# A change to a kernel

A Trainium2 kernel in raw Bass. Each change is traced through the code before it is run; then its result is given, and at the end why.

## The inputs

From the reference program:

~~~python
kernel_name = 'mk_vit_tower_postln_d1_tok_img256_r4_e53fb5'
~~~

The reference program's inputs, by name, type and shape:

~~~text
x: float32 [4, 64, 56, 56]
L0_tok_W1: float32 [576, 64]
L0_tok_b1: float32 [64]
L0_tok_W2: float32 [64, 576]
L0_tok_b2: float32 [576]
L0_tok_W3: float32 [576, 64]
L0_tok_b3: float32 [64]
L0_attn_edge_index: int32 [2, 16384]
L0_attn_edge_attr: float32 [16384, 3]
L0_attn_Wq: float32 [64, 64]
L0_attn_bq: float32 [64]
L0_attn_Wk: float32 [64, 64]
L0_attn_bk: float32 [64]
L0_attn_Wv: float32 [64, 64]
L0_attn_bv: float32 [64]
L0_attn_Wo: float32 [64, 64]
L0_attn_bo: float32 [64]
L0_attn_We: float32 [3, 8]
L0_attn_be: float32 [8]
L0_ffn_gate_w: float32 [64, 16]
L0_ffn_gate_b: float32 [16]
L0_ffn_w1: float32 [16, 64, 128]
L0_ffn_b1: float32 [16, 128]
L0_ffn_w2: float32 [16, 128, 64]
L0_ffn_b2: float32 [16, 64]
L0_ffn_gamma: float32 [64]
L0_ffn_beta: float32 [64]
~~~

## The kernel

This version passes the check below. Parts that the changes do not touch are left out, as marked.

~~~python
from contextlib import ExitStack
import numpy as np
import concourse.bass as bass
from concourse import mybir
ALU = mybir.AluOpType
ACT = mybir.ActivationFunctionType
AX = mybir.AxisListType
F32 = mybir.dt.float32
BF16 = mybir.dt.bfloat16
I32 = mybir.dt.int32
U32 = mybir.dt.uint32
B, C, HW, K = 4, 64, 56, 3
# ... lines 13 to 18 left out
CH = 8 * HW
NCH = N // CH
TM = CH // 4
# ... lines 22 to 37 left out
        self.eng, self.sem, self.base, self.n = eng, sem, 0, 0
# ... lines 39 to 44 left out
class Core:
    def __init__(self, nc, io, out, ctx):
# ... lines 47 to 68 left out
        self.d_qk = scratch("qk_parts", [3, 2, B * C, N], BF16)
# ... lines 70 to 73 left out
def setup_phase(k):
    nc, io = k.nc, k.io
    with ExitStack() as ctx:
        def sb(name, shape, dt):
            return ctx.enter_context(nc.sbuf_tensor(name, shape, dt))
        def sem(name):
            return ctx.enter_context(nc.semaphore(name))
# ... lines 81 to 130 left out
        with nc.Block() as block:
            @block.sync
            def _(sp):
# ... lines 134 to 139 left out
                def load(dst, src):
                    n_load[0] += 16
                    sp.dma_start(dst, src).then_inc(loaded, 16)
# ... lines 143 to 170 left out
            def _(pool):
                nc.gpsimd.memset(zero[:], 0.0).then_inc(zeroed, 1)
                pool.wait_ge(indexed, 1)
                for t in range(KT):
                    nc.gpsimd.indirect_dma_start(
                        attr[:, t, :], None, io["L0_attn_edge_attr"],
                        bass.IndirectOffsetOnAxis(ap=edge[:, t:t + 1], axis=0)).then_inc(gathered, 16)
                pool.wait_ge(bmax_own, 1)
                nc.gpsimd.partition_all_reduce(gmax[:], bmax[:], P, bass.bass_isa.ReduceOp.max).then_inc(bmax_all, 1)
# ... lines 180 to 215 left out
                                    ps[g % 2][:, 0:n * W].bitcast(I32), 16, 0xFF80,
                                    ALU.logical_shift_right, ALU.bitwise_and).then_inc(taken, 1)
                dve.wait_ge(taken, NB)
                step(v.tensor_tensor(keyf, keyi[:], index[:].unsqueeze(2).to_broadcast([P, EC, W]), ALU.add))
                step(v.tensor_reduce(best[:], keyf.rearrange("p c (h r) -> p h c r", r=2), AX.XY, ALU.max))
                step(v.tensor_scalar(has[:], best[:], float(KEY_BASE), None, ALU.is_ge))
                v.tensor_scalar(edge[:], best[:], float(-KEY_BASE), 0.0, ALU.add, ALU.max).then_inc(indexed, 1)
                dve.wait_ge(loaded, n_load[0])
                for s, t in enumerate(TAPS_LO):
                    step(v.tensor_copy(k.w2[:, s, 0:C], w2raw[:, t::K * K]))
                    step(v.tensor_scalar(k.b2[0:C, s:s + 1], b2raw[0:C, t:t + 1], 0.5, None, ALU.mult))
                for s, t in enumerate(TAPS_HI):
                    step(v.tensor_copy(k.w2[:, s, C:P], w2raw[:, t::K * K]))
                    step(v.tensor_scalar(k.b2[C:P, s:s + 1], b2raw[C:P, t:t + 1], 0.5, None, ALU.mult))
                step(v.memset(k.w1[C:P, NSLOT - 1, :], 0.0))
                step(v.memset(k.w2[:, NSLOT - 1, C:P], 0.0))
                step(v.memset(k.w3[C:P, NSLOT - 1, :], 0.0))
                step(v.memset(k.b2[C:P, NSLOT - 1:NSLOT], 0.0))
                step(v.tensor_scalar(k.w3[:], k.w3[:], 0.5, None, ALU.mult))
                step(v.tensor_scalar(k.wqk[C:P, 0:C], k.wqk[C:P, 0:C], float(HD) ** -0.5, None, ALU.mult))
                step(v.tensor_scalar(k.bqk[0:C, :], k.bqk[0:C, :], float(HD) ** -0.5, None, ALU.mult))
                step(v.tensor_copy(k.ident_bf[:], k.ident[:]))
                dve.wait_ge(gathered, 16 * KT)
                for a in range(3):
                    w = we[:, a * H:a * H + H].unsqueeze(1).to_broadcast([P, KT, H])
                    x = attr[:, :, a:a + 1].to_broadcast([P, KT, H])
                    step(v.tensor_tensor((term if a else bias)[:], x, w, ALU.mult))
                    if a:
                        step(v.tensor_tensor(bias[:], bias[:], term[:], ALU.add))
                step(v.tensor_tensor(bias[:], bias[:], be[:].unsqueeze(1).to_broadcast([P, KT, H]), ALU.add))
                step(v.tensor_tensor(bias[:], bias[:], has[:].unsqueeze(2).to_broadcast([P, KT, H]), ALU.mult))
                step(v.tensor_copy(masked[:], bias[:]))
                step(v.memset(masked[TAIL:P, KT - 1, :], -3.0e38))
                v.tensor_reduce(bmax[:], masked[:].rearrange("p t h -> p h t"), AX.X, ALU.max).then_inc(bmax_own, 1)
                dve.wait_ge(bmax_all, 1)
                step(v.tensor_tensor(bias[:], bias[:], gmax[:].unsqueeze(1).to_broadcast([P, KT, H]), ALU.subtract))
                step(v.tensor_copy(parts[:, :, :, 0], bias[:]))
                step(v.tensor_tensor(bias[:], bias[:], parts[:, :, :, 0], ALU.subtract))
                step(v.tensor_copy(parts[:, :, :, 1], bias[:]))
                step(v.tensor_tensor(bias[:], bias[:], parts[:, :, :, 1], ALU.subtract))
                v.tensor_copy(parts[:, :, :, 2], bias[:]).then_inc(split, 1)
                dve.wait_ge(turned, 1)
                for g in range(4):
                    n = min(1024, NP - 1024 * g)
                    step(v.tensor_copy(rows[:, 1024 * g:1024 * g + n], pt[g][0:3 * H, 0:n]))
                v.memset(k.values[:], 0.0).then_inc(rowed, 1)
def tok_phase(k):
    nc, io = k.nc, k.io
    with ExitStack() as ctx:
        def sb(name, shape, dt):
            return ctx.enter_context(nc.sbuf_tensor(name, shape, dt))
        def bank(name):
            return ctx.enter_context(nc.psum_tensor(name, [P, 512], F32))
        def sem(name):
            return ctx.enter_context(nc.semaphore(name))
        raw = sb("image", [P, N], F32)
        pad_row = [sb(f"padded_and_a_row_on{i}", [P, PADW, PADW], F32) for i in range(2)]
        pad_col = [sb(f"padded_and_a_column_on{i}", [P, PADW, PADW], F32) for i in range(2)]
        h1 = sb("hidden", [C, CH], F32)
        th = sb("gate_tanh", [P, 2, CH], F32)
        ts = sb("gated_taps", [P, NSLOT, CH], F32)
        hT = sb("h_chunk", [P, CH], F32)
        hTb = sb("h_image", [P, NP], F32)
        part = sb("qk_parts_chunk", [P, 3, CH], BF16)
        rest = sb("qk_rest", [P, CH], F32)
        amax = sb("qk_abs_max", [P, B * NCH], F32)
        amax_b = sb("qk_abs_max_image", [P, B], F32)
        kmax = sb("k_abs_max", [C, B], F32)
        bound = sb("score_bound", [C, B], F32)
        head_sum = sb("head_sum", [C, C], F32)
        bmx = sb("bound_max", [C, 1], F32)
        bmx_all = sb("bound_max_all", [C, 1], F32)
        p_h1 = bank("p_h1")
        p_s = [bank("p_s0"), bank("p_s1")]
        p_h = bank("p_h")
        p_qk = bank("p_qk")
        p_tm = bank("p_tm")
        p_v = [bank("p_v0"), bank("p_v1")]
        img_in = sem("image_loaded")
        zero_pool = sem("padding_zeroed_pool")
# ... lines 296 to 302 stand in the diff
        th_rdy = sem("tanh_ready")
        ts_rdy = sem("gated_ready")
        h_sum = sem("h_summed")
        h_rdy = sem("h_ready")
        hc_rdy = sem("h_chunk_ready")
        qk_sum = sem("qk_summed")
        hi_rdy = sem("hi_ready")
        r1_rdy = sem("rest_ready")
        mid_rdy = sem("mid_ready")
        lo_rdy = sem("lo_ready")
        stored = sem("qk_stored")
        tm_sum = sem("token_major_summed")
        tm_rdy = sem("token_major_ready")
        v_sum = sem("values_summed")
        v_rdy = sem("values_ready")
        am_rdy = sem("abs_max_of_chunk_ready")
        kmv = sem("k_max_moved")
        bsum = sem("bounds_summed")
        ball = sem("bound_shared")
        bown = sem("abs_max_ready")
        bmul = sem("bound_products_ready")
        bone = sem("bound_of_heads_ready")
        const_in = sem("head_sum_loaded")
        flagged = sem("flag_ready")
        ones = sem("ones_set")
        NV = -(-KT // 8)
        LAST = B * NCH - 1
        PIECES = 4 * NCH
        def window(buf, c, tap):
            ki, kj = tap // K, tap % K
            return buf[:, bass.ds(c * 8 + ki, 8), kj:kj + HW]
        def slot_buf(b, s):
            return (pad_col if s == 3 else pad_row)[b % 2]
        def shifted(b, r, rows):
            at = bass.ds(r + 1, rows)
            return ((pad_row[b % 2][0:C, at, 1:HW + 1], slice(0, C)),
                    (pad_row[b % 2][C:P, bass.ds(r, rows), 1:HW + 1], slice(C, P)),
                    (pad_col[b % 2][0:C, at, 1:HW + 1], slice(0, C)),
                    (pad_col[b % 2][C:P, at, 0:HW], slice(C, P)))
        def image_chunks(eng, b, chunk):
            first = 2 if b == 0 else 1
            for c in range(first):
                chunk(c, c + b * NCH, min(2, c + b * NCH))
            with eng.Fori(first, NCH - 1) as c:
                chunk(c, c + b * NCH, 2)
            chunk(NCH - 1, b * NCH + NCH - 1, 2)
        image = raw[:].rearrange("p (r c) -> p r c", r=HW)
        with nc.Block() as block:
            @block.sync
            def _(sp):
                sp.sem_inc(stored, 1)
                def load(b):
                    for half in range(2):
                        sp.dma_start(raw[half * C:half * C + C, :],
                                     io["x"][b].rearrange("c h w -> c (h w)")).then_inc(img_in, 16)
                load(0)
                sp.dma_start(head_sum[:], io["c_head_sum"]).then_inc(const_in, 16)
                sp.wait_ge(pad_act, 2)
                sp.wait_ge(pad_dve, 2)
# ... lines 362 to 382 stand in the diff
                nc.gpsimd.memset(pad_row[0][:], 0.0).then_inc(zero_pool, 1)
                nc.gpsimd.memset(pad_row[1][:], 0.0).then_inc(zero_pool, 1)
# ... lines 385 to 408 stand in the diff
            def _(pe):
                pe.sem_inc(h_sum, 1)
                pe.sem_inc(s_sum, 1)
                pe.sem_inc(qk_sum, 1)
                pe.sem_inc(tm_sum, 1)
                pe.sem_inc(v_sum, 1)
                mm = nc.tensor.matmul
                def hidden(b, c, s):
                    m = mm(p_h1[0:C, 0:CH], k.w1[:, s, :], window(slot_buf(b, s), c, TAPS_LO[s]),
                           start=(s == 0), stop=(s == NSLOT - 1))
                    if s == NSLOT - 1:
                        m.then_inc(h1_sum, 1)
                def gate(it, s):
                    if s == 0:
                        pe.wait_ge(h1_rdy, it + 2)
                    pe.wait_ge(th_rdy, it * NSLOT + max(0, s - 1) + 1)
                    mm(p_s[s % 2][:, 0:CH], k.w2[:, s, :], h1[:], start=True, stop=True).then_inc(s_sum, 1)
                def mix(it, s):
                    if s == 0:
                        pe.wait_ge(h_rdy, it + 1)
                    pe.wait_ge(ts_rdy, it * NSLOT + s + 2)
                    m = mm(p_h[C:P, 0:CH], k.w3[:, s, :], ts[:, s, :], start=(s == 0), stop=(s == NSLOT - 1))
                    if s == NSLOT - 1:
                        m.then_inc(h_sum, 1)
                def products(it):
                    pe.wait_ge(hc_rdy, it + 1)
                    pe.wait_ge(r1_rdy, it + 1)
                    mm(p_qk[:, 0:CH], k.wqk[C:P, :], hT[C:P, :], start=True, stop=True).then_inc(qk_sum, 1)
                    pe.wait_ge(tm_rdy, it + 1)
                    for j in range(4):
                        m = mm(p_tm[0:TM, j * C:j * C + C], hT[C:P, j * TM:j * TM + TM], k.ident[C:P, C:P],
                               start=True, stop=True)
                    m.then_inc(tm_sum, 1)
                pe.wait_ge(pad_act, 2)
                pe.wait_ge(pad_dve, 2)
                for s in range(NSLOT):
                    hidden(0, 0, s)
                for b in range(B):
                    def chunk(c, it, age):
                        last = isinstance(c, int) and c == NCH - 1
                        gate(it, 0)
                        gate(it, 1)
                        for s in range(NSLOT):
                            if s + 2 < NSLOT:
                                gate(it, s + 2)
                            if not last:
# ... lines 455 to 461 stand in the diff
                            products(it - 1)
                    image_chunks(pe, b, chunk)
                    pe.wait_ge(h_rdy, b * NCH + NCH + 1)
                    for t in range(KT):
                        g = t // 8
                        if t % 8 == 0:
                            pe.wait_ge(v_rdy, b * NV + max(0, g - 1) + 1)
                        m = min(P, N - t * P)
                        i = mm(p_v[g % 2][0:m, (t % 8) * C:(t % 8) * C + C], hTb[C:P, t * P:t * P + m], k.wv[C:P, :],
                               start=True, stop=True)
                        if t % 8 == 7 or t == KT - 1:
                            i.then_inc(v_sum, 1)
                products(LAST)
                pe.wait_ge(bmul, 1)
                pe.wait_ge(const_in, 16)
                mm(p_h1[0:C, 0:B], head_sum[:], bound[:], start=True, stop=True).then_inc(bsum, 1)
            @block.scalar
            def _(act):
                act.sem_inc(h1_rdy, 1)
                act.sem_inc(th_rdy, 1)
                act.sem_inc(h_rdy, 1)
                a = nc.scalar.activation
                act.wait_ge(img_in, 32)
                act.wait_ge(zero_pool, 1)
                for dst, at in shifted(0, 0, HW)[0:2]:
                    a(dst, image[at], ACT.Copy).then_inc(pad_act, 1)
                def take_h(b, c, it):
                    act.wait_ge(h_sum, it + 2)
                    act.wait_ge(qk_sum, it + 1)
                    act.wait_ge(tm_sum, it + 1)
                    act.wait_ge(v_sum, b * NV + 1)
                    a(hT[C:P, :], p_h[C:P, 0:CH], ACT.Identity, bias=k.b3[C:P, :]).then_inc(hc_rdy, 1)
# ... lines 494 to 500 stand in the diff
                    def chunk(c, it, age):
                        act.wait_ge(h1_sum, it + 1)
                        act.wait_ge(s_sum, it * NSLOT + 1)
                        a(h1[:], p_h1[0:C, 0:CH], ACT.Relu, bias=k.b1[:]).then_inc(h1_rdy, 1)
                        if isinstance(c, int) and c == 0:
                            if b:
                                take_h(b - 1, NCH - 1, it - 1)
                        else:
                            take_h(b, c - 1, it - 1)
                        for s in range(NSLOT):
                            act.wait_ge(s_sum, it * NSLOT + s + 2)
# ... lines 512 to 518 stand in the diff
                high_part(LAST - 1)
                high_part(LAST)
            @block.vector
            def _(dve):
                dve.sem_inc(ts_rdy, 1)
                dve.sem_inc(r1_rdy, 1)
                dve.sem_inc(tm_rdy, 1)
                dve.sem_inc(v_rdy, 1)
                dve.sem_inc(am_rdy, 1)
                v = nc.vector
                v.memset(pad_col[0][:], 0.0).then_inc(zero_dve, 1)
                dve.wait_ge(zero_dve, 1)
                dve.wait_ge(img_in, 32)
                for dst, at in shifted(0, 0, HW)[2:4]:
                    v.tensor_copy(dst, image[at]).then_inc(pad_dve, 1)
                v.memset(k.values[:, :, 0:KT - 1, HD], 1.0).then_inc(ones, 1)
                v.memset(k.values[0:TAIL, :, KT - 1, HD], 1.0).then_inc(ones, 1)
                def take_products(it):
                    dve.wait_ge(tm_sum, it + 2)
                    v.tensor_tensor(k.x_tm[:, bass.ds(it * 4, 4), :], p_tm[0:TM, 0:4 * C].rearrange(
                        "p (t c) -> p t c", c=C), k.bo[:].unsqueeze(1).to_broadcast([TM, 4, C]), ALU.add).then_inc(tm_rdy, 1)
                    dve.wait_ge(hi_rdy, it + 1)
# ... lines 541 to 558 stand in the diff
                                dve.wait_ge(h_sum, it + 1)
                            v.scalar_tensor_tensor(
                                out=ts[:, s, :].rearrange("p (r c) -> p r c", r=8),
# ... lines 562 to 569 stand in the diff
                        n = min(8, KT - 8 * g)
                        m = P if n == 8 else TAIL
                        out = k.values[0:m, b * H:b * H + H, 8 * g:8 * g + n, 0:HD]
                        bias = k.bv[0:m, :].rearrange("p (h d) -> p h d", d=HD).unsqueeze(2).to_broadcast([m, H, n, HD])
                        v.tensor_tensor(out, p_v[g % 2][0:m, 0:n * C].rearrange("p (t h d) -> p h t d", h=H, d=HD),
                                        bias, ALU.add).then_inc(v_rdy, 1)
                take_products(LAST - 1)
                take_products(LAST)
                dve.wait_ge(am_rdy, B * NCH + 1)
                v.tensor_reduce(amax_b[:], amax[:].rearrange("p (b c) -> p b c", c=NCH), AX.X,
                                ALU.max).then_inc(bown, 1)
                dve.wait_ge(bown, 1)
                dve.wait_ge(kmv, 16)
                v.tensor_tensor(bound[:], amax_b[0:C, :], kmax[:], ALU.mult).then_inc(bmul, 1)
                dve.wait_ge(bsum, 1)
                v.tensor_reduce(bmx[:], p_h1[0:C, 0:B], AX.X, ALU.max).then_inc(bone, 1)
                dve.wait_ge(ball, 1)
                v.tensor_scalar(k.flag[:], bmx_all[0:1, :], SCORE_LIMIT, None, ALU.is_gt).then_inc(flagged, 1)
                dve.wait_ge(flagged, 1)
class Stage:
    LOADS = 8
    def __init__(self, k, ctx, name, n):
        nc = k.nc
        self.k = k
        self.q = [ctx.enter_context(nc.sbuf_tensor(f"{name}_q{i}", [P, NP], BF16)) for i in range(n)]
        self.kk = [ctx.enter_context(nc.sbuf_tensor(f"{name}_k{i}", [P, NP], BF16)) for i in range(n)]
        self.const_in = ctx.enter_context(nc.semaphore(f"{name}_constants"))
        self.cleared = ctx.enter_context(nc.semaphore(f"{name}_cleared"))
    def clear(self):
        for t in self.q + self.kk:
            self.k.nc.gpsimd.memset(t[:], 0.0).then_inc(self.cleared, 1)
    def constants(self, sp):
        sp.wait_ge(self.cleared, 2 * len(self.q))
        for q, kk in zip(self.q, self.kk):
            sp.dma_start(q[BIAS_ROW:SHIFT_ROW, :], self.k.io["c_ones"]).then_inc(self.const_in, 16)
            sp.dma_start(kk[SHIFT_ROW:SHIFT_ROW + 3, :], self.k.io["c_ones"]).then_inc(self.const_in, 16)
    def load(self, sp, i, bh, sem):
        k = self.k
        r = 3 * HD
        for a in range(3):
            src = k.d_qk[a, 0, bass.ds(bh * HD, HD), :].unsqueeze(0).to_broadcast([3, HD, N])
            sp.dma_start(self.q[i][a * r:a * r + r, 0:N], src).then_inc(sem, 16)
            src = k.d_qk[:, 1, bass.ds(bh * HD, HD), :]
            sp.dma_start(self.kk[i][a * r:a * r + r, 0:N], src).then_inc(sem, 16)
        sp.dma_start(self.kk[i][BIAS_ROW:SHIFT_ROW, 0:N],
                     k.d_bias[bass.ds(bh, 1), :, 0:N].rearrange("o a n -> (o a) n")).then_inc(sem, 16)
        sp.dma_start(self.q[i][SHIFT_ROW:SHIFT_ROW + 3, :],
                     k.d_shift[bass.ds(bh, 1)].rearrange("o a n -> (o a) n")).then_inc(sem, 16)
def maximum_phase(k):
    nc = k.nc
    with ExitStack() as ctx:
        def sem(name):
            return ctx.enter_context(nc.semaphore(name))
        def sb(name, shape, dt):
            return ctx.enter_context(nc.sbuf_tensor(name, shape, dt))
        stage = Stage(k, ctx, "max", 1)
        rowmax = sb("row_max", [P, KT], F32)
        parts = sb("shift_parts_tm", [P, 3, KT], BF16)
        rows = sb("shift_rows", [3 * KT, P], BF16)
        scores = ctx.enter_context(nc.psum_tensor("max_scores", [P, NCH, 512], F32))
        turned = ctx.enter_context(nc.psum_tensor("max_turned", [P, 1024], BF16))
        staged = sem("max_staged")
        scored = sem("max_scored")
        reduced = sem("max_reduced")
        split = sem("max_split")
        flipped = sem("max_flipped")
        rowed = sem("max_rowed")
        stored = sem("max_stored")
        one = sem("max_step")
        with nc.Block() as block:
            @block.gpsimd
            def _(pool):
                stage.clear()
            @block.sync
            def _(sp):
                sp.sem_inc(stored, 1)
                stage.constants(sp)
                sp.wait_ge(stage.const_in, 32)
                need = sp.value_load(k.flag[0:1, 0:1], min_val=0, max_val=1)
                with sp.If(need > 0):
                    with sp.Fori(0, B * H) as bh:
# ... lines 651 to 653 left out
                        sp.dma_start(k.d_shift[bass.ds(bh, 1)].rearrange("o a (t p) -> (o a t) p", p=P),
                                     rows[:]).then_inc(stored, 16)
                    sp.wait_ge(stored, 16 * B * H + 1)
            @block.tensor
            def _(pe):
                pe.wait_ge(stage.const_in, 32)
                need = pe.value_load(k.flag[0:1, 0:1], min_val=0, max_val=1)
                with pe.If(need > 0):
                    with pe.Fori(0, B * H) as bh:
                        with pe.Fori(0, KT) as t:
                            pe.wait_ge(staged, bh * (16 * Stage.LOADS) + 16 * Stage.LOADS)
                            pe.wait_ge(reduced, bh * KT + t + 1)
                            for c in range(NCH):
                                mm = nc.tensor.matmul(scores[:, c, 0:CH], stage.q[0][:, bass.ds(t * P, P)],
# ... lines 668 to 674 left out
            def _(dve):
# ... lines 676 to 681 left out
                with dve.If(need > 0):
                    with dve.Fori(0, B * H) as bh:
                        with dve.Fori(0, KT) as t:
                            dve.wait_ge(scored, bh * KT + t + 1)
                            v.tensor_reduce(rowmax[:, bass.ds(t, 1)], scores[:, :, 0:CH], AX.XY,
# ... lines 687 to 695 left out
                        dve.wait_ge(stored, bh * 16 + 1)
                        dve.wait_ge(flipped, bh + 1)
                        v.tensor_copy(rows[:], turned[0:3 * KT, 0:P]).then_inc(rowed, 1)
def attention_phase(k):
    nc = k.nc
    UNIT = 2
    UNITS = (KT - 1) // UNIT
    AHEAD = 3
    RING = 6
# ... lines 705 to 713 left out
    with ExitStack() as ctx:
        def sem(name):
            return ctx.enter_context(nc.semaphore(name))
# ... lines 717 to 737 left out
        stored = [sem(f"mixed_stored{i}") for i in range(2)]
        tail_clean = sem("tail_slot_zeroed")
        sums_clean = sem("sums_bank_zeroed")
        with nc.Block() as block:
            @block.gpsimd
            def _(pool):
# ... lines 744 to 747 left out
                with pool.Fori(0, PAIRS - 1) as pair:
                    for i in range(2):
                        pool.wait_ge(used, (pair * 2 + i + 1) * (BATCHES * NCH) + SPARE)
                        nc.gpsimd.tensor_copy(vst[i][:], k.values[:, bass.ds(pair * 2 + 2 + i, 1)].rearrange(
                            "p o t d -> p (o t) d")).then_inc(v_staged[i], 1)
            @block.sync
            def _(sp):
                sp.sem_inc(stored[0], 1)
                sp.sem_inc(stored[1], 1)
                def store(i, pair):
                    sp.wait_ge(mx_out, (pair * 2 + i) * NCH + NCH + 1)
                    for g in range(GROUPS):
                        sp.dma_start(k.d_mix[bass.ds(pair * 2 + i, 1), g].rearrange("o r n -> (o r) n"),
                                     mixed[i][32 * g:32 * g + HD + 1, :]).then_inc(stored[i], 16)
# ... lines 762 to 764 left out
                with sp.Fori(0, PAIRS - 1) as pair:
# ... lines 766 to 771 left out
                for i in range(2):
                    sp.wait_ge(stored[i], 16 * GROUPS * PAIRS + 1)
            @block.tensor
            def _(pe):
                mm = nc.tensor.matmul
                def scores(i, c, it, u):
                    pe.wait_ge(e_rdy, it * UNITS + u + 1)
                    for j in range(UNIT):
                        t = u * UNIT + j
                        m = mm(p_sc[u % AHEAD][:, j, 0:CH], stage.kk[i][:, t * P:t * P + P],
                               stage.q[i][:, bass.ds(c * CH, CH)], start=True, stop=True)
                    m.then_inc(s_rdy, 1)
                def tail_scores(i, c, it):
                    pe.wait_ge(te_rdy, it + 1)
                    mm(p_tl[:, 0:CH], stage.kk[i][:, (KT - 1) * P:KT * P], stage.q[i][:, bass.ds(c * CH, CH)],
# ... lines 787 to 799 left out
                def chunk(i, c, bh, ahead):
                    it = bh * NCH + c
                    tail_scores(i, c, it)
                    for u in range(UNITS):
                        if u + AHEAD < UNITS:
                            scores(i, c, it, u + AHEAD)
                        else:
                            ahead(u + AHEAD - UNITS)
                        batches = [g for g in range(BATCHES) if unit_of(g) == u]
                        for g in batches:
                            mix(i, it, g)
                        if u == TAIL_AT:
                            tail_mix(i, it)
# ... lines 813 to 817 left out
                def head(pair, i, last):
                    bh = pair * 2 + i
                    with pe.Fori(0, NCH - 1) as c:
                        pe.wait_ge(v_staged[i], pair + 1)
                        chunk(i, c, bh, lambda u: scores(i, c + 1, bh * NCH + c + 1, u))
# ... lines 823 to 827 left out
                    chunk(i, NCH - 1, bh, next_head)
# ... lines 829 to 831 left out
                with pe.Fori(0, PAIRS - 1) as pair:
# ... lines 833 to 837 left out
            def _(act):
# ... lines 839 to 842 left out
                with act.Fori(0, B * H * NCH) as it:
                    for u in range(UNITS):
                        act.wait_ge(s_rdy, it * UNITS + u + 1)
                        act.wait_ge(used, it * BATCHES + freed_by(u) + SPARE)
                        at = (u % RING) * UNIT
                        a(probs[:, at:at + UNIT, :], p_sc[u % AHEAD][:, :, 0:CH], ACT.Exp).then_inc(e_rdy, 1)
# ... lines 849 to 853 left out
            def _(dve):
# ... lines 855 to 857 left out
                with dve.Fori(0, PAIRS) as pair:
                    for i in range(2):
                        with dve.Fori(0, NCH) as c:
                            it = (pair * 2 + i) * NCH + c
                            dve.wait_ge(stored[i], pair * (16 * GROUPS) + 1)
                            dve.wait_ge(used, it * BATCHES + BATCHES + SPARE)
                            v.tensor_copy(mixed[i][:, bass.ds(c * CH, CH)], p_mx[:, 0:CH]).then_inc(mx_out, 1)
def project_phase(k):
    nc = k.nc
    SEG = N * H // P
    with ExitStack() as ctx:
        def sem(name):
            return ctx.enter_context(nc.semaphore(name))
# ... lines 871 to 891 left out
        with nc.Block() as block:
            @block.sync
            def _(sp):
# ... lines 895 to 903 left out
                with sp.Fori(0, 2) as b:
                    for c in range(NCH):
# ... lines 906 to 909 left out
                        for half in range(2):
                            at = slice(half * C, half * C + C)
                            heads = bass.ds(b * H + half * 2 * H, H)
                            for g in range(GROUPS):
                                sp.dma_start(num[i][at, g, :], k.d_mix[heads, g, 0:HD, cols]).then_inc(num_in[i], 16)
                            sp.dma_start(rcb[i][at, :], k.d_recip[heads, cols].unsqueeze(1).to_broadcast(
                                [H, HD, CH])).then_inc(num_in[i], 16)
            @block.gpsimd
            def _(pool):
                with pool.Fori(0, 2) as b:
# ... lines 920 to 926 left out
            def _(dve):
# ... lines 928 to 935 left out
                with dve.Fori(0, 2) as b:
                    for c in range(NCH):
# ... lines 938 to 948 left out
                        for half in range(2):
                            x = k.x_tm[:, bass.ds(b * NT + half * 2 * NT + c * 4, 4), :]
# ... lines 951 to 953 left out
            def _(pe):
                pe.sem_inc(y_sum, 1)
                with pe.Fori(0, 2) as b:
                    for c in range(NCH):
# ... lines 958 to 961 left out
                        for half in range(2):
                            at = slice(half * C, half * C + C)
                            for j in range(4):
                                m = nc.tensor.matmul(p_y[i][0:TM, half, j * C:j * C + C],
                                                     o[i][at, j * TM:j * TM + TM], k.wo[at, :], start=True, stop=True)
# ... lines 967 to 982 left out
    def vector(self, dve, x, before=None, after=None):
# ... lines 984 to 1022 left out
def moe_phase(k):
# ... lines 1024 to 1026 left out
    with ExitStack() as ctx:
        def sem(name):
            return ctx.enter_context(nc.semaphore(name))
# ... lines 1030 to 1054 left out
        with ExitStack() as c1:
# ... lines 1056 to 1069 left out
            with nc.Block() as block:
                @block.sync
                def _(sp):
                    sp.dma_start(b1raw[:], io["L0_ffn_b1"]).then_inc(b1_in, 16)
                    def load(dst, src):
                        sp.dma_start(dst, src).then_inc(loaded, 16)
                    for half in range(2):
                        at = slice(half * C, half * C + C)
                        load(w1raw[at], io["L0_ffn_w1"].rearrange("e c f -> c e f"))
                        load(gwraw[at], io["L0_ffn_gate_w"])
                        load(fold[at, :], io["c_ident"][0:C, 0:C])
# ... lines 1081 to 1095 left out
                def _(dve):
# ... lines 1097 to 1103 left out
                    for dst, src in ((w1l, w1part), (gwl, gwpart)):
                        step(v.tensor_copy(dst[:, 0:2], src[:, 0:2]))
                        step(v.tensor_copy(dst[0:C, 2], src[0:C, 2]))
                        step(v.tensor_copy(dst[C:P, 2], src[C:P, 0]))
                    dve.wait_ge(b1_flip, 1)
                    step(v.tensor_copy(b1t[:], pb[:, 0:EXP]))
        with ExitStack() as c2:
# ... lines 1111 to 1131 left out
            lo_rdy = sem2("x_lo_ready")
# ... lines 1133 to 1138 left out
            with nc.Block() as block:
                @block.gpsimd
                def _(pool):
                    with pool.Fori(0, NTA // 8) as it2:
                        for i in range(2):
                            it = it2 * 2 + i
                            pool.wait_ge(flipped, it2 * 2 + 1)
                            for d in range(2):
                                nc.gpsimd.tensor_copy(xd[i][:, :, d, :], x_tm[:, bass.ds(it * 4, 4), :]).then_inc(doubled, 1)
                @block.tensor
                def _(pe):
# ... lines 1150 to 1157 left out
                    with pe.Fori(0, NTA // 8) as it2:
                        for i in range(2):
# ... lines 1160 to 1162 left out
                            pe.wait_ge(lo_rdy, it + 2)
                            pe.wait_ge(lg_rdy, it + 1)
                            for j in range(4):
                                at = bass.ds(it * CH + j * TM, TM)
                                for a, xs in enumerate((x_hm, x_hm, x_hl)):
                                    m = nc.tensor.matmul(p_lg[0:TM, j * EXP:j * EXP + EXP], xs[:, at], gwl[:, a, :],
# ... lines 1169 to 1171 left out
                def _(act):
                    a = nc.scalar.activation
                    with act.Fori(0, NTA // 8) as it2:
                        for i in range(2):
                            it = it2 * 2 + i
                            act.wait_ge(flipped, it + 2)
                            at = bass.ds(it * CH, CH)
                            a(x_hm[:, at], p_x[i][:, 0:CH], ACT.Identity).then_inc(hi_rdy, 1)
                            a(x_hl[0:C, at], p_x[i][0:C, 0:CH], ACT.Identity).then_inc(hi_rdy, 1)
# ... lines 1181 to 1183 left out
                def _(dve):
                    dve.sem_inc(rest_rdy, 1)
                    dve.sem_inc(lg_rdy, 1)
                    dve.sem_inc(lo_rdy, 1)
                    v = nc.vector
                    step = Steps(dve, tops)
                    with dve.Fori(0, NTA // 8) as it2:
                        for i in range(2):
                            it = it2 * 2 + i
                            at = bass.ds(it * CH, CH)
                            dve.wait_ge(hi_rdy, it * 2 + 2)
                            dve.wait_ge(lo_rdy, it + 1)
                            v.tensor_tensor(rest[:], p_x[i][:, 0:CH], x_hm[:, at], ALU.subtract).then_inc(rest_rdy, 1)
                            dve.wait_ge(rest_rdy, it + 2)
                            v.tensor_copy(x_hm[C:P, at], rest[C:P, :]).then_inc(mid_rdy, 1)
                            dve.wait_ge(mid_rdy, it + 1)
                            v.tensor_tensor(x_hl[C:P, at], rest[C:P, :], x_hm[C:P, at], ALU.subtract).then_inc(lo_rdy, 1)
# ... lines 1201 to 1213 left out
                            step(v.tensor_copy(top[:, bass.ds(it * 4, 4), :], m8[:, :, 0:2]))
                            step(v.tensor_copy(topi[:, bass.ds(it * 4, 4), :], i8[:, :, 0:2]))
# ... lines 1216 to 1228 left out
        with ExitStack() as c3:
# ... lines 1230 to 1252 left out
            h_sum = sem3("hid_summed")
# ... lines 1254 to 1269 left out
            def tiles(it):
                return bass.ds(it * 4, 4)
            def spread(column):
                return column.unsqueeze(2).to_broadcast([TM, 4, C])
            with nc.Block() as block:
                @block.gpsimd
                def _(pool):
# ... lines 1277 to 1292 left out
                    with pool.Fori(2, CHUNKS) as it:
# ... lines 1294 to 1306 left out
                def _(pe):
# ... lines 1308 to 1319 left out
                    def first(it, i, e):
                        at = bass.ds(it * CH, CH)
                        pe.wait_ge(h_rdy, it * EXP + e - (1 if e else 0) + 1)
                        for a, xs in enumerate((x_hm, x_hm, x_hl)):
                            m = mm(p_hid[e % 2][:, 0:CH], w1l[:, a, e, :], xs[:, at], start=(a == 0), stop=(a == 2))
                        m.then_inc(h_sum, 1)
# ... lines 1326 to 1345 left out
                    def chunk(it, i, has_prev, has_next):
                        for e in range(0, EXP, 2):
                            if e + 2 < EXP:
                                first(it, i, e + 2)
                                first(it, i, e + 3)
                            elif has_next:
                                first(it + 1, 1 - i, 0)
                                first(it + 1, 1 - i, 1)
                            if e == 0:
                                biases(it, i)
                            second(it, e)
                            if e == 2 and has_prev:
                                fold_halves(it - 1)
                            if e == 8 and has_next:
                                flip_gates(it + 1)
# ... lines 1361 to 1363 left out
                    chunk(0, 0, False, True)
                    with pe.Fori(0, CHUNKS // 2 - 1) as it2:
                        chunk(it2 * 2 + 1, 1, True, True)
                        chunk(it2 * 2 + 2, 0, True, True)
                    chunk(CHUNKS - 1, 1, True, False)
                    fold_halves(CHUNKS - 1)
                @block.scalar
                def _(act):
# ... lines 1372 to 1380 left out
                    def relu(it, e):
                        act.wait_ge(h_sum, it * EXP + e + 1)
# ... lines 1383 to 1395 left out
                    def chunk(it, i, prev, prev2, has_next):
                        for e in range(EXP):
                            relu(it, e)
                            if e == 1 and prev:
                                take_sums(it - 1)
                            if e == 4 and prev2:
                                square(1, it - 2)
                            if e == 7 and prev2:
                                root(1, it - 2)
                            if e == 11 and prev:
                                square(0, it - 1)
                            if e == 13 and prev:
                                root(0, it - 1)
                            if e == 11 and has_next:
                                take_gates(it + 1, 1 - i)
                    take_gates(0, 0)
                    chunk(0, 0, False, False, True)
                    chunk(1, 1, True, False, True)
                    with act.Fori(1, CHUNKS // 2 - 1) as it2:
                        chunk(it2 * 2, 0, True, True, True)
                        chunk(it2 * 2 + 1, 1, True, True, True)
                    chunk(CHUNKS - 2, 0, True, True, True)
                    chunk(CHUNKS - 1, 1, True, True, False)
# ... lines 1419 to 1425 left out
                def _(dve):
# ... lines 1427 to 1464 left out
                    def chunk(it, prev, prev2):
                        for e in range(EXP):
                            gate_hidden(it, e)
                            if prev2:
                                if e == 0:
                                    total(1, it - 2)
                                if e == 1:
                                    mean(1, it - 2)
                                if e == 2:
                                    subtract_mean(1, it - 2)
                                if e == 5:
                                    total_squares(1, it - 2)
                                if e == 8:
                                    reciprocal(1, it - 2)
                                if e == 9:
                                    multiply(1, it - 2)
                            if prev:
                                if e == 6:
                                    add_residual(it - 1)
                                if e == 7:
                                    total(0, it - 1)
                                if e == 8:
                                    mean(0, it - 1)
                                if e == 10:
                                    subtract_mean(0, it - 1)
                                if e == 12:
                                    total_squares(0, it - 1)
                                if e == 14:
                                    reciprocal(0, it - 1)
                                if e == 15:
                                    multiply(0, it - 1)
                    chunk(0, False, False)
                    chunk(1, True, False)
                    with dve.Fori(2, CHUNKS) as it:
                        chunk(it, True, True)
# ... lines 1500 to 1548 left out
~~~

## The check

Each version is built for the chip and then run in the instruction-level simulator with its race detector on. The run must end, and the outputs must be finite and agree with the reference within bounds. A version can fail by a data race, a semaphore race, a deadlock, NaN or inf, wrong values, a read of memory that it has not written, or a refusal by the build. The simulator fills memory that was never written with NaN and refuses most reads of bytes that still belong to an earlier tile.

## Change 1, to the kernel above

~~~diff
--- before.py
+++ after.py
@@ -296,7 +296,7 @@
         zero_dve = sem("padding_zeroed_dve")
         pad_act = sem("first_image_padded_act")
         pad_dve = sem("first_image_padded_dve")
-        pad_pool = sem("image_padded_pool")
+        pad_next = sem("image_padded")
         h1_sum = sem("hidden_summed")
         h1_rdy = sem("hidden_ready")
         s_sum = sem("gate_summed")
@@ -362,21 +362,20 @@
                 load(1)
                 def store(b, c):
                     sp.wait_ge(lo_rdy, c + b * NCH + 2)
-                    for j in range(3):
-                        for i in range(2):
-                            sp.dma_start(k.d_qk[j, i, b * C:b * C + C, bass.ds(c * CH, CH)],
-                                         part[i * C:i * C + C, j, :]).then_inc(stored, 16)
+                    for i in range(2):
+                        sp.dma_start(k.d_qk[:, i, b * C:b * C + C, bass.ds(c * CH, CH)].rearrange("j r n -> r j n"),
+                                     part[i * C:i * C + C]).then_inc(stored, 16)
                 for b in range(B):
                     with sp.Fori(0, NCH - 2) as c:
                         store(b, c)
                     if b + 2 < B:
-                        sp.wait_ge(pad_pool, (b + 1) * PIECES)
+                        sp.wait_ge(pad_next, (b + 1) * PIECES)
                         load(b + 2)
                     store(b, NCH - 2)
                     store(b, NCH - 1)
                 sp.wait_ge(bown, 1)
                 sp.dma_start(kmax[:], amax_b[C:P, :]).then_inc(kmv, 16)
-                sp.wait_ge(stored, 16 * 6 * B * NCH + 1)
+                sp.wait_ge(stored, 16 * 2 * B * NCH + 1)
             @block.gpsimd
             def _(pool):
                 pool.sem_inc(lo_rdy, 1)
@@ -385,24 +384,11 @@
                 nc.gpsimd.memset(pad_col[1][:], 0.0).then_inc(zero_pool, 1)
                 pool.wait_ge(zero_pool, 3)
                 def low_part(it):
-                    pool.wait_ge(stored, it * 96 + 1)
+                    pool.wait_ge(stored, it * 32 + 1)
                     pool.wait_ge(mid_rdy, it + 1)
                     nc.gpsimd.tensor_tensor(part[:, 2, :], rest[:], part[:, 1, :], ALU.subtract).then_inc(lo_rdy, 1)
-                    pool.wait_ge(lo_rdy, it + 2)
-                for b in range(B):
-                    if b + 1 < B:
-                        pool.wait_ge(img_in, b * 32 + 64)
-                        pool.wait_ge(h_sum, b * NCH + 1)
-                    def chunk(c, it, age):
-                        if b + 1 < B:
-                            for dst, at in shifted(b + 1, c * 8, 8):
-                                nc.gpsimd.tensor_copy(dst, image[at, bass.ds(c * 8, 8), :]).then_inc(pad_pool, 1)
-                            pool.wait_ge(pad_pool, b * PIECES + c * 4 + 4)
-                        if age == 2:
-                            low_part(it - 2)
-                    image_chunks(pool, b, chunk)
-                low_part(LAST - 1)
-                low_part(LAST)
+                with pool.Fori(0, B * NCH) as it:
+                    low_part(it)
                 pool.wait_ge(bone, 1)
                 nc.gpsimd.partition_all_reduce(bmx_all[:], bmx[:], C, bass.bass_isa.ReduceOp.max).then_inc(ball, 1)
             @block.tensor
@@ -455,7 +441,7 @@
                                 hidden(b, c + 1, s)
                             elif b + 1 < B:
                                 if s == 0:
-                                    pe.wait_ge(pad_pool, (b + 1) * PIECES)
+                                    pe.wait_ge(pad_next, (b + 1) * PIECES)
                                 hidden(b + 1, 0, s)
                             mix(it, s)
                         if age:
@@ -494,7 +480,7 @@
                     a(hTb[C:P, bass.ds(c * CH, CH)], p_h[C:P, 0:CH], ACT.Identity, bias=k.b3[C:P, :]).then_inc(h_rdy, 1)
                 def high_part(it):
                     act.wait_ge(qk_sum, it + 2)
-                    act.wait_ge(stored, it * 96 + 1)
+                    act.wait_ge(stored, it * 32 + 1)
                     act.wait_ge(am_rdy, it + 1)
                     a(part[:, 0, :], p_qk[:, 0:CH], ACT.Identity, bias=k.bqk[:]).then_inc(hi_rdy, 1)
                 for b in range(B):
@@ -512,7 +498,7 @@
                             act.wait_ge(ts_rdy, it * NSLOT + max(0, s - 1) + 1)
                             a(th[:, s % 2, :], p_s[s % 2][:, 0:CH], ACT.Tanh, bias=k.b2[:, s:s + 1],
                               scale=0.5).then_inc(th_rdy, 1)
-                            if s == 2 and age == 2:
+                            if s == 0 and age == 2:
                                 high_part(it - 2)
                     image_chunks(act, b, chunk)
                 take_h(B - 1, NCH - 1, LAST)
@@ -541,18 +527,25 @@
                     dve.wait_ge(lo_rdy, it + 1)
                     v.scalar_tensor_tensor(out=rest[:], in0=p_qk[:, 0:CH], scalar=k.bqk[:], in1=part[:, 0, :],
                                            op0=ALU.add, op1=ALU.subtract).then_inc(r1_rdy, 1)
-                    dve.wait_ge(stored, it * 96 + 1)
+                    dve.wait_ge(stored, it * 32 + 1)
                     dve.wait_ge(r1_rdy, it + 2)
                     v.tensor_copy(part[:, 1, :], rest[:]).then_inc(mid_rdy, 1)
                     v.tensor_reduce(amax[:, bass.ds(it, 1)], part[:, 0, :], AX.X, ALU.max,
                                     apply_absolute_value=True).then_inc(am_rdy, 1)
                 for b in range(B):
                     if b == 0:
+                        dve.wait_ge(zero_pool, 3)
                         dve.wait_ge(pad_act, 2)
                         dve.wait_ge(pad_dve, 2)
                     else:
-                        dve.wait_ge(pad_pool, b * PIECES)
+                        dve.wait_ge(pad_next, b * PIECES)
+                    if b + 1 < B:
+                        dve.wait_ge(img_in, b * 32 + 64)
+                        dve.wait_ge(h_sum, b * NCH + 1)
                     def chunk(c, it, age):
+                        if b + 1 < B:
+                            for dst, at in shifted(b + 1, c * 8, 8):
+                                v.tensor_copy(dst, image[at, bass.ds(c * 8, 8), :]).then_inc(pad_next, 1)
                         for s in range(NSLOT):
                             dve.wait_ge(th_rdy, it * NSLOT + s + 2)
                             if s == 0:
@@ -562,8 +555,8 @@
                                 in0=th[:, s % 2, :].rearrange("p (r c) -> p r c", r=8), scalar=1.0,
                                 in1=window(slot_buf(b, s), c, TAPS_LO[s]), op0=ALU.add,
                                 op1=ALU.mult).then_inc(ts_rdy, 1)
-                        if age == 2:
-                            take_products(it - 2)
+                            if s == 1 and age == 2:
+                                take_products(it - 2)
                     image_chunks(dve, b, chunk)
                     for g in range(NV):
                         dve.wait_ge(v_sum, b * NV + g + 2)
~~~

### Trace

1. Hunks in order.
- `pad_pool` becomes `pad_next` (semaphore).
- SP `store`: six DMAs per chunk become two, each DRAM [64,3,448] from `part` [64,3,448]. It touches `d_qk`, `part`, `stored`. The `pad_next` wait precedes `load(b + 2)`. The final count is 16\*2\*B\*NCH+1.
- Pool: padding copies go, with their waits on `img_in`, `h_sum`, `pad_pool` and the self-wait on `lo_rdy`. `low_part` runs in one Fori of 28 trips with `it * 32 + 1`.
- PE: waits on `pad_next` before `hidden(b + 1, 0, s)`.
- ACT: `high_part` has the 32 scale and moves from s==2 to s==0.
- DVE: 32 scale; waits on `zero_pool`, `img_in`, `h_sum`; four padding copies per chunk into `pad_row`/`pad_col[(b+1)%2]`; `take_products(it - 2)` moves to after slot 1.

2. Constants. N = 56\*56 = 3136, CH = 448, NCH = 7, B\*NCH = 28, PIECES = 28, LAST = 27.

3. Name check. The old `pad_pool` was used at SP, Pool, PE and DVE. Each of those uses is replaced or removed in the diff. No printed line still names it.

4. New DMA shape. `k.d_qk[:, i, b * C:b * C + C, ...]` is [3,64,448], rearranged to [64,3,448]. `part[i * C:i * C + C]` is [64,3,448], both BF16. On the SBUF side dim 0 is the partition and j steps along the row, so no later dim moves partitions. The destination names each element once. Elements map j to j, as the six old DMAs did. The last dim is contiguous, so there are 3 runs per row, far below the limit of descriptors per engine.

5. `stored` count. It starts at 1 by `sp.sem_inc(stored, 1)`. Each chunk adds 32. After chunks 0..it-1 the value is 32it+1: it=0 gives 1, it=13 gives 417, and the end gives 897 = 16\*2\*28+1. Could a partial count from store(it) satisfy the wait that guards store(it-1)? Store(it) is issued only after `lo_rdy` reaches it+2, and `low_part(it)` itself waits for `stored` at 32it+1. Stores of different chunks are therefore never in flight together, and each threshold is a full count. This matters because the Trainium skill's DMA page says intermediate values say nothing about which bytes landed.

6. Pool self-wait removed. Does `low_part(it+1)` overlap `low_part(it)` on `part[:, 2, :]`? It waits `stored` at 32(it+1)+1, which needs store(it), which needs `lo_rdy` at it+2, the completion of `low_part(it)`. The output write is ordered. The reads of `rest` and `part[:, 1, :]` come after `mid_rdy` at it+1. DVE overwrites `rest` only after `dve.wait_ge(lo_rdy, it + 1)`, and `part[:, 1, :]` only after `stored`. The tail `partition_all_reduce` touches `bmx` and `bmx_all`, not these. The removed `img_in` and `h_sum` waits served only the padding.

7. Padding into buffer 1, b=0. DVE waits `zero_pool` 3 (`pad_row[0]`, `pad_row[1]`, `pad_col[1]` cleared), `pad_act` 2, `pad_dve` 2 and `img_in` 64. SP issues `load(1)` after `pad_act` 2 and `pad_dve` 2, so 64 arrives without any later DVE work. `h_sum` 1 is the initial value. `raw` holds image 1 at that point.

8. Padding for b=1 into buffer 0. Readers of image 0's padding are PE `hidden` and DVE's `in1=window(...)`. DVE waits `h_sum` at 8, i.e. the last mix of chunk 6. That mix needed every `ts_rdy` of the chunk, hence all DVE window reads completed; the image 0 `hidden` matmuls precede it on PE, and matmuls complete in program order. The old ACT writes are covered by `pad_act`. The same holds at b=2 with 15.

9. Do consecutive padding copies overlap without a wait? Trip c writes rows 8c+1..8c+8 in the lower half and 8c..8c+7 in the upper half of `pad_row`, and 8c+1.. in both halves of `pad_col`. The next trip is 8 rows on, and the four pieces differ in buffer or half. All are disjoint. The window reads of image b use the other buffer. Reads of image b+1 wait `pad_next` at (b+1)\*28, set by 4\*7 increments per image. Source and destination halves match in partitions, all in SBUF and F32, legal for DVE.

10. Reload of `raw`. `load(b + 2)` follows `pad_next` at 28 or 56, so all DVE reads are done. DVE at b=1 waits `img_in` 96. SP reaches `load(2)` after stores 0..4 and `pad_next` 28. Store 4 needs take_products(4), done in DVE chunk 6, which precedes b=1. At b=2, 128 needs store 11, from take_products(11) in chunk 13. Each comes before the waiting point, so no cycle.

11. Reverse question: can SP, stuck on `pad_next`, starve DVE? In chunk 6 the padding is issued before slot 0. take_products(4) there needs `stored` for chunks 0..3 only, all issued in SP's Fori. PE's wait at s==0 of chunk 6 is likewise after gates 0 to 2, which need only th 0, while DVE's copies come first in that chunk.

12. Moved `high_part` and `take_products`, middle trip it=10. ACT emits tanh slot 0, then high_part(8): `qk_sum` 10 comes from products(8) at PE's end of chunk 9; `am_rdy` 9 from take_products(7) in DVE chunk 9; `stored` 257 from store(7). None needs anything later in chunk 10. DVE after slot 1 needs `tm_sum` 10 (products(8)), `hi_rdy` 9 (high_part(8), after tanh 0) and `lo_rdy` 9 (low_part(7)). ACT's tanh 1 follows high_part(8) and needs no take_products(8). First trip it=2: `qk_sum` 2 is products(0) at the end of PE chunk 1, whose `r1_rdy` 1 and `tm_rdy` 1 are initial. It proceeds.

13. Image boundary, it=7. PE's products(5) waits `r1_rdy` 6 and `tm_rdy` 6, given by take_products(4) in chunk 6, and `hc_rdy` 6, given by take_h in ACT chunk 6. ACT then does relu and take_h(6) before slot 0 tanh, with `tm_sum` 7 from products(5). PE's value products wait `h_rdy` 8, which that take_h supplies. DVE drains the values, then enters b=1. It closes.

14. End. Loops cover take_products 0..25, then 26 and 27 follow; high_part the same. products(27) needs `r1_rdy` 28 from take_products(26), whose high_part(26) does not need products(27). Pool's 28 trips match, then `bone`.

15. PSUM. `p_qk` is read by ACT, then by DVE after `hi_rdy`, and rewritten after `r1_rdy`. `p_tm` is rewritten after `tm_rdy`. Neither bank gains a concurrent reader. `part[:, 0, :]` is rewritten after `am_rdy` and `stored`.

16. Weighing. No fault was found in the counts, overlaps or waiting chains. The riskiest new access is DVE's padding write into image b-1's buffer, closed by `dve.wait_ge(h_sum, b * NCH + 1)`, with `zero_pool` 3 for the first use. A residual risk is how the builder handles the rearranged DRAM pattern with a register offset. The forecast is a pass.

Verdict before the run: it passes the check (chance of passing: 88 in 100).

### Result

The version passed the check.

## Why change 1 passed

A near version deadlocked:

~~~text
DeadlockException: Deadlock detected!
simulate(): machine quiescent with 17 timeline(s) still parked — deadlock:
  Core 0: PE waits for DVE, DVE waits for ACT, ACT waits for PE.
  The program has branches, so an instruction said to be still to come may never run.
  Core 0: PE is stuck at I-873 (Matmult, kernel.py:403): image_padded (Sem120) is 27 and must be >= 28. DVE I-2277 (TensorCopy, kernel.py:55
~~~

From that version to this one:

~~~diff
--- before.py
+++ after.py
@@ -544,4 +544,7 @@
                         dve.wait_ge(h_sum, b * NCH + 1)
                     def chunk(c, it, age):
+                        if b + 1 < B:
+                            for dst, at in shifted(b + 1, c * 8, 8):
+                                v.tensor_copy(dst, image[at, bass.ds(c * 8, 8), :]).then_inc(pad_next, 1)
                         for s in range(NSLOT):
                             dve.wait_ge(th_rdy, it * NSLOT + s + 2)
@@ -553,7 +556,4 @@
                                 in1=window(slot_buf(b, s), c, TAPS_LO[s]), op0=ALU.add,
                                 op1=ALU.mult).then_inc(ts_rdy, 1)
-                            if s < 4 and b + 1 < B:
-                                dst, at = shifted(b + 1, c * 8, 8)[s]
-                                v.tensor_copy(dst, image[at, bass.ds(c * 8, 8), :]).then_inc(pad_next, 1)
                             if s == 1 and age == 2:
                                 take_products(it - 2)
~~~

The tightest place is the last chunk of an image. PE issues `gate(it, 0)`, `gate(it, 1)` and `gate(it, 2)`, then at slot 0 meets `pe.wait_ge(pad_next, (b + 1) * PIECES)`, 28 for the first image. It issues no `gate(it, 3)` until that wait passes. The passing version puts `for dst, at in shifted(b + 1, c * 8, 8):` at the head of DVE's chunk, before any `th_rdy` wait of that chunk, so all four pieces complete without further help from PE.

The near version issued piece s after slot s, under `if s < 4 and b + 1 < B:`. The fourth piece then followed DVE's slot 3 work, behind `dve.wait_ge(th_rdy, it * NSLOT + s + 2)`. That needs the tanh of slot 3, which needs `gate(it, 3)`, behind PE's wait. Slots 0 to 2 could finish, giving 6 * 4 + 3 = 27. The message reads "image_padded (Sem120) is 27 and must be >= 28", with PE waiting for DVE, DVE for ACT and ACT for PE. That the stopped trip is chunk 6 of image 0 follows from the count.

The rule comes from the code: each engine issues its stream in order, so the increments that PE awaits must not depend on gates behind its own wait.

The trace in hindsight. The forecast was right. Step 11 decided it: it asked about PE's wait at slot 0 of chunk 6 and closed it with "DVE's copies come first in that chunk". Its words on gates 0 to 2, "which need only th 0", are false. `gate(it, 0)` also runs `pe.wait_ge(h1_rdy, it + 2)`, 8 at it = 6, supplied by the Relu that ACT issues before that chunk's tanh. The conclusion stands. The other counts hold on recount: `stored` ends at 897, `h_sum` is 8 and 15, and the waits of it = 10 are 10, 9 and 257. The pass settles for the simulator the doubt in step 16 about building the rearranged DRAM pattern. Its behaviour on a chip is not run.

To carry over. When copies that signal another engine are moved into a loop of slots, find the last increment and check that the waits before it do not need work which the waiting engine issues only after its wait.
